# A change to a kernel

A Trainium2 kernel in Tile for eight cores. Each change is traced through the code before it is run; then its result is given, and at the end why.

## The inputs

From the reference program:

~~~python
kernel_name = 'mk_macaron_d2_jaxref_r8_83d8ac'
~~~

The reference program's inputs, by name, type and shape, before any split over the cores:

~~~text
L0_attn_x: bfloat16 [16, 512, 128]
L0_attn_Wq: bfloat16 [128, 128]
L0_attn_bq: bfloat16 [128]
L0_attn_Wk: bfloat16 [128, 128]
L0_attn_bk: bfloat16 [128]
L0_attn_Wv: bfloat16 [128, 128]
L0_attn_bv: bfloat16 [128]
L0_attn_Wo: bfloat16 [128, 128]
L0_attn_bo: bfloat16 [128]
L0_ffn_router_w: bfloat16 [128, 8]
L0_ffn_w1: bfloat16 [8, 128, 256]
L0_ffn_w3: bfloat16 [8, 128, 256]
L0_ffn_w2: bfloat16 [8, 256, 128]
L1_attn_ln_w: bfloat16 [128]
L1_attn_ln_b: bfloat16 [128]
L1_attn_W_qkv: bfloat16 [128, 384]
L1_attn_b_qkv: bfloat16 [384]
L1_attn_W_proj: bfloat16 [128, 128]
L1_attn_b_proj: bfloat16 [128]
L1_ffn_Wg: bfloat16 [128, 8]
L1_ffn_bg: bfloat16 [8]
L1_ffn_W1: bfloat16 [8, 128, 512]
L1_ffn_b1: bfloat16 [8, 512]
L1_ffn_W2: bfloat16 [8, 512, 128]
L1_ffn_b2: bfloat16 [8, 128]
~~~

## The kernel

This version passes the check below. Parts that the changes do not touch are left out, as marked.

~~~python
import concourse.bass as bass
import concourse.tile as tile
from concourse import mybir
BF = mybir.dt.bfloat16
HF = mybir.dt.float16
F32 = mybir.dt.float32
AF = mybir.ActivationFunctionType
OP = mybir.AluOpType
AX = mybir.AxisListType
P = 128
NB = 2
NT = 4
T = 512
E = 8
EPS = 1e-5
SCALE = 1.0 / (8.0 ** 0.5)
SHIFT1 = 30.0
SAFE = (1e18, 1e33)
LAGS = (0.5, 0.0, 0.3, 0.3)
URGENT = 40.0
def input_shard_spec():
    return {"L0_attn_x": (("core_a", "core_b", "hbm"), None, None)}
LAT = {"PE": 0.20, "ACT": 0.13, "DVE": 0.13, "POOL": 0.13, "SP": 2.0}
PSUM_BASE = {"mm": 0, "y": 4, "misc": 6}
class Buf:
    def __init__(self, tag=None, ap=None, shape=None, dt=None):
        self.tag, self.ap, self.shape, self.dt = tag, ap, shape, dt
        self.writers, self.readers, self.users = [], [], 0
        self.slot = None
    def __getitem__(self, k):
        return self.ap[k]
class Op:
    __slots__ = ("eng", "dur", "fn", "deps", "succ", "bufs", "prio", "left", "bias", "ready", "end", "idx", "lag", "tile")
class Graph:
    def __init__(self):
        self.ops = []
        self.bias = 0.0
    def op(self, eng, dur, fn, r=(), w=(), rw=(), after=(), lag=0.0, tile=None):
        o = Op()
        o.tile = tile
        o.lag = lag
        o.eng, o.dur, o.fn, o.bias, o.idx = eng, dur, fn, self.bias, len(self.ops)
        o.succ, o.ready, o.end = [], 0.0, None
        deps = set(after)
        for b in r:
            deps.update(b.writers)
            b.readers.append(o)
        for b in rw:
            deps.update(b.writers)
            deps.update(b.readers)
            b.writers, b.readers = [o], []
        for b in w:
            b.writers.append(o)
        o.bufs = list(dict.fromkeys(list(r) + list(w) + list(rw)))
        for b in o.bufs:
            b.users += 1
        o.deps = deps
        for d in deps:
            d.succ.append(o)
        o.left = len(deps)
        self.ops.append(o)
        return o
    def schedule(self, slots, alloc):
        for o in reversed(self.ops):
            o.prio = o.dur + max((s.prio - s.bias + (LAT.get(o.eng, 0.0) if s.eng != o.eng else 0.0) for s in o.succ), default=0.0)
            o.prio += o.bias
        free = {}
        state = {t: [0.0] * n for t, n in slots.items()}
        cand = [o for o in self.ops if o.left == 0]
        order, tiling = [], None
        def pick(b, taken=()):
            st = [None if (b.tag, i) in taken else t for i, t in enumerate(state[b.tag])]
            if b.shape == "pair":
                fit = [(max(st[i], st[i + 1]), i) for i in (0, 2) if st[i] is not None and st[i + 1] is not None]
            else:
                fit = [(t, i) for i, t in enumerate(st) if t is not None]
            return min(fit) if fit else None
        while cand:
            best = {}
            for o in cand:
                t = max(free.get(o.eng, 0.0), o.ready)
                ok, taken = True, set()
                for b in o.bufs:
                    if b.tag is not None and b.slot is None:
                        p = pick(b, taken)
                        if p is None:
                            ok = False
                            break
                        taken.add((b.tag, p[1]))
                        t = max(t, p[0])
                if not ok:
                    continue
                k = best.get(o.eng)
                if k is None or (t + 0.03 < k[0]) or (t <= k[0] + 0.03 and o.prio > k[1].prio):
                    best[o.eng] = (t, o)
            assert best, [(o.eng, o.prio, [b.tag for b in o.bufs]) for o in cand]
            t, o = min(best.values(), key=lambda x: (x[0], -x[1].prio))
            cand.remove(o)
            for b in o.bufs:
                if b.tag is not None and b.slot is None:
                    b.slot = pick(b)[1]
                    state[b.tag][b.slot] = None
                    if b.shape == "pair":
                        state[b.tag][b.slot + 1] = None
            o.end = t + o.dur
            if o.eng == "PE" and o.tile != tiling:
                o.end += 0.12
                tiling = o.tile
            free[o.eng] = o.end
            order.append((t, len(order), o))
            for b in o.bufs:
                b.users -= 1
                if b.users == 0 and b.tag is not None:
                    e = o.end + LAT.get(o.eng, 0.0)
                    state[b.tag][b.slot] = e
                    if b.shape == "pair":
                        state[b.tag][b.slot + 1] = e
            for s in o.succ:
                s.left -= 1
                s.ready = max(s.ready, o.end + s.lag + (LAT.get(o.eng, 0.0) if s.eng != o.eng or o.eng == "DVE" else 0.0))
                if s.left == 0:
                    cand.append(s)
        assert len(order) == len(self.ops), "operations left over"
        for t, _, o in sorted(order, key=lambda x: x[:2]):
            for b in o.bufs:
                if b.ap is None:
                    alloc(b)
            if o.fn is not None:
                o.fn()
        return max(o.end for o in self.ops)
def kernel(tc, ins, outs):
    nc = tc.nc
    V, S, G, PE, SY = nc.vector, nc.scalar, nc.gpsimd, nc.tensor, nc.sync
    ET = mybir.EngineType
    from contextlib import ExitStack
    ctx = ExitStack()
    with ctx:
        cp = ctx.enter_context(tc.sbuf_pool(name="consts", bufs=1))
        ps = ctx.enter_context(tc.psum_pool(name="ps", bufs=1))
        gr = Graph()
        slots = {"mm": 4, "y": 2, "misc": 2}
        sb = {}
        def tag(name, n, shape, dt):
            sb[name] = [cp.tile(shape, dt, name="%s_%d" % (name, i)) for i in range(n)]
            slots[name] = n
        for name, n, shape, dt in (
            ("st", 3, [P, NT, 6], F32), ("mv", 4, [P, NT, 2], F32), ("ve", 3, [P, NT], F32), ("rstd", 4, [P, NT], F32),
            ("nb", 3, [P, NT], F32), ("xn", 2, [P, NT, P], HF), ("xT", 4, [P, T], HF),
            ("l", 3, [P, NT, E], F32), ("m8", 3, [P, NT, E], F32), ("d", 3, [P, NT, E], F32), ("th", 3, [P, NT, E], F32),
            ("msk", 3, [P, NT, E], F32), ("den", 3, [P, NT, E], F32), ("ex", 3, [P, NT, E], F32),
            ("em", 3, [P, NT, E], F32), ("s2", 3, [P, NT], F32), ("s8", 3, [P, NT], F32), ("r2", 3, [P, NT], F32), ("wd", 3, [P, NT], F32),
            ("comb", 4, [P, NT, E], F32), ("cb", 3, [P, NT, E], HF), ("cT", 3, [P, T], HF),
            ("cbc", 8, [P, T], HF), ("xw", 10, [P, T], HF), ("sg", 10, [P, T], HF), ("h", 5, [P, T], HF),
            ("h1", 5, [P, 2, T], HF), ("QT", 2, [P, 8, T], HF), ("KT", 2, [P, T], HF), ("qa", 2, [P, T], HF),
            ("p0", 5, [P, 4, 2, 160], BF), ("p1", 5, [P, 4, T], BF), ("r", 2, [P, T], F32), ("o", 2, [P, T], F32),
            ("oT", 2, [P, T], HF), ("z", 3, [P, P], F32), ("zc", 2, [P, T], F32), ("junk", 1, [P, T], F32), ("tot", 2, [P, 2], F32), ("Vz", 2, [P, NT * 4, 160], HF),
        ):
            tag(name, n, shape, dt)
        uid = [0]
        def alloc(b):
            if b.tag in PSUM_BASE:
                shape = [P, 2, T] if b.shape == "pair" else b.shape
                key = "%s%d_%s_%s" % (b.tag, b.slot, "x".join(map(str, shape)), "h" if b.dt == HF else "b" if b.dt == BF else "f")
                b.ap = ps.tile(shape, b.dt or F32, name=key, tag=key, offset=2048 * (PSUM_BASE[b.tag] + b.slot))
            elif b.tag is not None:
                b.ap = sb[b.tag][b.slot]
        def sbuf(t):
            return Buf(t)
        def psum(t, shape, dt=F32):
            return Buf(t, shape=shape, dt=dt)
        def const(name, shape, dt):
            return Buf(None, cp.tile(shape, dt, name=name))
        def op(eng, dur, fn, **kw):
            return gr.op(eng, dur, fn, **kw)
        xb = [const("xb%d" % b, [P, NT, P], BF) for b in range(NB)]
        rw = const("rw", [P, E], BF)
        w1 = [const("w1%d" % i, [P, n, 256], BF) for i, n in enumerate((2, 6))]
        w3 = [const("w3%d" % i, [P, n, 256], BF) for i, n in enumerate((2, 6))]
        w2 = [const("w2%d" % i, [P, n, 2, P], BF) for i, n in enumerate((2, 6))]
        wraw = const("wraw", [P, 4, P], BF)
        bcols = const("bcols", [P, 6], BF)
        wqkv1 = const("wqkv1", [P, 3 * P], BF)
        wproj1 = const("wproj1", [P, P], BF)
        bob = const("bob", [P, 2, P], BF)
        b2 = const("b2", [P, P], BF)
        wgx = const("wgx", [P, E], BF)
        wgb = const("wgb", [P, E], BF)
        big = cp.tile([P, E * (1024 + 16)], BF, name="big")
        W1x = Buf(None, big[:, 0:E * 512].rearrange("p (e f) -> p e f", e=E))
        W1b = Buf(None, big[:, E * 512:E * 1024].rearrange("p (e f) -> p e f", e=E))
        W2 = const("W2", [P, E, 4, P], BF)
        def arrives(t, *bufs):
            op("DMA%d" % uid[0], t, None, w=bufs)
            uid[0] += 1
        def ldx(b):
            SY.dma_start(out=xb[b][:], in_=ins["L0_attn_x"][b].rearrange("(p t) h -> p t h", t=NT))
        ldx(0)
        SY.dma_start(out=rw[:], in_=ins["L0_ffn_router_w"][:, :])
        for i, (a, z) in enumerate(((0, 2), (2, 8))):
            SY.dma_start(out=w1[i][:], in_=ins["L0_ffn_w1"][a:z].rearrange("e h f -> h e f"))
            SY.dma_start(out=w3[i][:], in_=ins["L0_ffn_w3"][a:z].rearrange("e h f -> h e f"))
            SY.dma_start(out=w2[i][:], in_=ins["L0_ffn_w2"][a:z].rearrange("e (f c) h -> f e c h", f=P))
            if i == 0:
                ldx(1)
        for i, n in enumerate(("Wq", "Wk", "Wv", "Wo")):
            SY.dma_start(out=wraw[:, i, :], in_=ins["L0_attn_" + n][:, :])
        colsrc = [ins["L0_attn_bq"], ins["L0_attn_bv"],
                  ins["L1_attn_b_qkv"][0:128], ins["L1_attn_b_qkv"][256:384],
                  ins["L1_attn_ln_w"], ins["L1_attn_ln_b"]]
        with nc.allow_non_contiguous_dma(reason="bias columns"):
            for i, s_ in enumerate(colsrc):
                SY.dma_start(out=bcols[:, i:i + 1], in_=s_.rearrange("(p o) -> p o", o=1))
        SY.dma_start(out=bob[:, 0, :], in_=ins["L0_attn_bo"][:].partition_broadcast(P))
        SY.dma_start(out=bob[:, 1, :], in_=ins["L1_attn_b_proj"][:].partition_broadcast(P))
        SY.dma_start(out=wqkv1[:], in_=ins["L1_attn_W_qkv"][:, :])
        SY.dma_start(out=wproj1[:], in_=ins["L1_attn_W_proj"][:, :])
        arrives(2.4, xb[0])
# ... lines 218 to 225 left out
        mhalf = cp.tile([P, 8], F32, name="mhalf")
        G.memset(mhalf[:], -0.5)
        ident = cp.tile([P, P], BF, name="ident")
# ... lines 229 to 231 left out
        identh = cp.tile([P, P], HF, name="identh")
# ... lines 233 to 244 left out
        warm = cp.tile([P, T], BF, name="warm")
        V.memset(warm[:], 0.0)
        wps = ps.tile([P, T], F32, name="wps", tag="wps", offset=2048 * (PSUM_BASE["misc"] + 1))
# ... lines 248 to 255 left out
        def fill(dur, fn, *bufs):
            op("POOL", dur, fn, w=bufs, after=rst)
        for t_ in sb["Vz"]:
            S.activation(t_[:].rearrange("p a b -> p (a b)"), warm[:, 0:1].to_broadcast([P, NT * 4 * 160]), AF.Copy)
        def make_sel():
            G.affine_select(out=sel[:], in_=sel[:], compare_op=OP.not_equal, fill=1.0, base=0,
                            pattern=[[-1, E], [0, P]], channel_multiplier=1)
        def make_ones():
            G.memset(onesz[:], 0.0)
            G.memset(onesz[:].rearrange("p (s w) -> p s w", w=40)[:, :, 0:8], 1.0)
        def make_mask():
            G.memset(mask[:], 1.0)
            G.affine_select(out=mask[:], in_=mask[:], compare_op=OP.is_ge, fill=0.0, base=0,
                            pattern=[[1, 160]], channel_multiplier=-1)
            G.affine_select(out=mask[:], in_=mask[:], compare_op=OP.is_ge, fill=0.0, base=31,
                            pattern=[[-1, 160]], channel_multiplier=1)
# ... lines 272 to 275 left out
        pay = [cp.tile([P, w], BF, name="pay%d" % i) for i, w in enumerate(width)]
# ... lines 277 to 279 left out
        okr = cp.tile([P, 1], HF, name="okr")
        okf = cp.tile([P, 1], F32, name="okf")
        flag = cp.tile([1, 1], mybir.dt.int32, name="flag")
        R = {n: sb[n][0] for n in ("st", "mv", "ve", "xn", "xT", "l", "m8", "d", "msk", "ex", "em", "s2", "s8", "cb", "comb",
# ... lines 284 to 287 left out
        def redo(b):
            x = xs[b]
            nA, nB = [0], [0]
            def bank(i, shape, dt=F32):
                key = "redo%d_%s_%s" % (i, "x".join(map(str, shape)), "h" if dt == HF else "f")
                return ps.tile(shape, dt, name=key, tag=key, offset=2048 * (PSUM_BASE["misc"] + i))
# ... lines 294 to 318 left out
            def gates(wr, eps):
# ... lines 320 to 327 left out
                V.tensor_tensor(R["msk"][:], l[:], m8[:, :, 1:2].to_broadcast([P, NT, E]), OP.is_ge)
                S.activation(ex[:], d[:], AF.Exp)
                V.tensor_tensor(em[:], ex[:], R["msk"][:], OP.mult)
                V.tensor_reduce(s2[:], em[:], AX.X, OP.add)
# ... lines 332 to 381 left out
            def attn(L, wq, wk_, wv, wo):
# ... lines 383 to 403 left out
                for hd in range(16):
                    r = slice(32 * (hd // 4), 32 * (hd // 4) + 32)
                    for qt in range(NT):
# ... lines 407 to 414 left out
                        V.tensor_reduce(mx[:], sc[:], AX.X, OP.max)
                        V.tensor_scalar(mx[:], mx[:], -SCALE, None, OP.mult)
                        S.activation(p[:], sc[:], AF.Exp, bias=mx[:], scale=SCALE, accum_out=R["ve"][:, 0:1])
                        V.reciprocal(R["ve"][:, 0:1], R["ve"][:, 0:1])
                        V.tensor_scalar(p[:], p[:], R["ve"][:, 0:1], None, OP.mult)
# ... lines 420 to 462 left out
        def mm1(out, lhsT, rhs, start=True, stop=True, **kw):
            PE.matmul(out, lhsT, rhs, start=start, stop=stop, **kw)
        rst = []
        def urgent(f):
            def g(*a, **k):
                gr.bias, old = URGENT, gr.bias
                r = f(*a, **k)
                gr.bias = old
                return r
            return g
# ... lines 473 to 475 left out
            def f():
                for t in range(NT):
                    V.bn_stats(st[:, t, :], x[:, t, :])
            op("DVE", 0.81, f, r=[x], w=[st])
            def f():
                for t in range(NT):
                    V.bn_aggr(mv[:, t, :], st[:, t, :])
                V.tensor_scalar(ve[:], mv[:, :, 1], EPS, None, OP.add)
# ... lines 484 to 504 left out
            def f():
                for t in range(NT):
                    PE.transpose(tp[:, t, :], xn[:, t, :], identh[:])
            op("PE", 0.30, f, r=[xn], w=[tp])
            def f():
                o, i = (xT[:].rearrange("h (p t) -> h t p", t=NT), tp[:]) if natural else \
                    (xT[:], tp[:].rearrange("p t q -> p (t q)"))
                if act:
                    S.activation(o, i, AF.Copy)
                else:
                    V.tensor_copy(o, i)
            op("ACT" if act else "DVE", 0.48 if act else 0.6 if natural else 0.33, f, r=[tp], w=[xT])
            return xT
        def transposed(cb, cT):
            ctp = psum("misc", [E, NT, P], HF)
            def f():
                for t in range(NT):
                    PE.transpose(ctp[:, t, :], cb[:, t, :], identh[:])
            op("PE", 0.30, f, r=[cb], w=[ctp])
            op("DVE", 0.33, lambda: V.tensor_copy(cT[0:E, :], ctp[:].rearrange("p t q -> p (t q)")), r=[ctp], w=[cT])
        @urgent
        def route2(xT, wr, exp):
            lp = psum("misc", [P, NT, E])
            m8, dm, th, k1, k2, wl, wd, cb, cT = (sbuf(n) for n in ("m8", "s2", "s8", "msk", "em", "r2", "wd", "cb", "cT"))
            def f():
                for t in range(NT):
                    mm1(lp[:, t, :], xT[:, t * P:(t + 1) * P], wr[:])
            op("PE", 0.1, f, r=[xT, wr], w=[lp])
            def f():
                for t in range(NT):
                    V.max(m8[:, t, :], lp[:, t, :])
                V.tensor_tensor(dm[:], m8[:, :, 1], m8[:, :, 0], OP.subtract)
            op("DVE", 0.5, f, r=[lp], w=[m8, dm])
            ae = op("ACT", 0.12, lambda: S.activation(th[:], dm[:], AF.Exp) if exp else
                    S.activation(th[:], dm[:], AF.Tanh, scale=0.5), r=[dm], w=[th])
            def f():
                V.tensor_tensor(k1[:], lp[:], m8[:, :, 0:1].to_broadcast([P, NT, E]), OP.is_ge)
                V.tensor_tensor(k2[:], lp[:], m8[:, :, 1:2].to_broadcast([P, NT, E]), OP.is_ge)
            op("DVE", 0.2, f, r=[lp, m8], w=[k1, k2])
            def f():
                if exp:
                    V.tensor_scalar(wl[:], th[:], 1.0, None, OP.add)
                    V.reciprocal(wd[:], wl[:])
                    V.tensor_scalar(wl[:], wd[:], -0.5, 0.5, OP.mult, OP.add)
                    V.tensor_scalar(wd[:], wd[:], -0.5, None, OP.add)
                else:
                    V.tensor_scalar(wl[:], th[:], 0.25, 0.25, OP.mult, OP.add)
                    V.tensor_scalar(wd[:], th[:], -0.5, None, OP.mult)
            op("DVE", 0.6 if exp else 0.15, f, r=[th], w=[wl, wd])
            def f():
                V.tensor_tensor(k2[:], k2[:], wl[:].unsqueeze(2).to_broadcast([P, NT, E]), OP.mult)
                V.tensor_tensor(k1[:], k1[:], wd[:].unsqueeze(2).to_broadcast([P, NT, E]), OP.mult)
                V.tensor_tensor(cb[:], k1[:], k2[:], OP.add)
# ... lines 558 to 561 left out
        def route(xT, wr, eps):
# ... lines 563 to 565 left out
            def f():
                for t in range(NT):
                    mm1(lp[:, t, :], xT[:, t * P:(t + 1) * P], wr[:])
            op("PE", 0.1, f, r=[xT, wr], w=[lp])
            def f():
                V.tensor_copy(l[:], lp[:])
                for t in range(NT):
                    V.max(m8[:, t, :], l[:, t, :])
            op("DVE", 0.55, f, r=[lp], w=[l, m8])
            def f():
                V.tensor_tensor(d[:], l[:], m8[:, :, 0:1].to_broadcast([P, NT, E]), OP.subtract)
                V.tensor_tensor(msk[:], l[:], m8[:, :, 1:2].to_broadcast([P, NT, E]), OP.is_ge)
            op("DVE", 0.2, f, r=[l, m8], w=[d, msk])
            op("ACT", 0.12, lambda: S.activation(th[:], d[:], AF.Tanh, scale=0.5), r=[d], w=[th])
            def f():
                V.tensor_scalar(den[:], th[:], -1.0, 1.0, OP.mult, OP.add)
                V.reciprocal(den[:], den[:])
            op("DVE", 0.5, f, r=[th], w=[den])
            def f():
                V.scalar_tensor_tensor(ex[:], th[:], 1.0, den[:], OP.add, OP.mult)
                V.tensor_tensor(em[:], ex[:], msk[:], OP.mult)
                V.tensor_reduce(s2[:], em[:], AX.X, OP.add)
                if eps:
                    V.tensor_reduce(s8[:], ex[:], AX.X, OP.add)
                    V.scalar_tensor_tensor(s2[:], s8[:], eps, s2[:], OP.mult, OP.add)
            op("DVE", 1.0 if eps else 0.6, f, r=[msk, th, den], w=[em, s2, ex] + ([s8] if eps else []))
            def f():
                V.reciprocal(r2[:], s2[:])
                V.scalar_tensor_tensor(comb[:], em[:], 0.5, r2[:].unsqueeze(2).to_broadcast([P, NT, E]),
                                       OP.mult, OP.mult)
                V.tensor_copy(cb[:], comb[:])
# ... lines 597 to 606 left out
                    op("DVE", 0.33, lambda: V.tensor_tensor(xw[:], cbc[:], xT[:], OP.mult), r=[cbc, xT], w=[xw])
                else:
                    op("POOL", 1.11, lambda: G.tensor_tensor(xw[:], cbc[:], xT[:], OP.mult), r=[cbc, xT], w=[xw])
                return xw
            bc = psum("misc", [P, T])
            op("PE", 0.27, lambda: mm1(bc[:], sel[:, e, :], cT[:]), r=[sel, cT], w=[bc], after=after)
            if e < 2:
                op("DVE", 0.6, lambda: V.tensor_tensor(xw[:], bc[:], xT[:], OP.mult), r=[bc, xT], w=[xw])
            else:
                cbc = sbuf("cbc")
                op("ACT", 0.48, lambda: S.activation(cbc[:], bc[:], AF.Copy), r=[bc], w=[cbc])
                op("POOL", 1.11, lambda: G.tensor_tensor(xw[:], cbc[:], xT[:], OP.mult), r=[cbc, xT], w=[xw])
            return xw
        def wsel(w, e):
            return (w[0], e) if e < 2 else (w[1], e - 2)
        drams = []
        def ffn0_head(x, act, exp):
            mv, rs = stats(x)
            xT = normT(x, mv, rs, act=act)
            cT, early = route2(xT, rw, exp)
            return xT, cT, early
        def ffn0(x, xout, act, tab):
            xT, cT, _ = ffn0_head(x, act, False)
            if not act:
                wb = psum("y", [P, T])
                for i in range(16):
                    op("PE", 0.22, lambda: mm1(wb[:], warm[:, 0:P], warm[:]), w=[wb], after=xT.writers)
            return ffn0_body(x, xout, tab, xT, cT, E, 2 if act else 9)
        def ffn0_body(x, xout, tab, xT, cT, near=2, ahead=2):
            cD = None
            if near < E:
                cD = Buf(None, nc.dram_tensor("gates%d" % len(drams), [E, T], HF))
                drams.append(cD)
                op("SP", 0.3, lambda: SY.dma_start(out=cD[:, :], in_=cT[0:E, :]), r=[cT], w=[cD])
            y = psum("y", [P, NT, P])
            n = [0]
            acts, gs, us, ds = [], [], [], []
            for e in range(E):
                xw = gate(xT, cT, cD, e, ds[2 * e - 12:2 * e - 11] if e >= 6 else [], near)
                (a1, e_), (a3, _), (a2, _) = wsel(w1, e), wsel(w3, e), wsel(w2, e)
                for fc in range(2):
                    g, u, sg, h = psum("mm", [P, T]), psum("mm", [P, T]), sbuf("sg"), sbuf("h")
                    gs.append(op("PE", 0.27, lambda a1=a1, e_=e_, fc=fc, g=g: mm1(
                        g[:], a1[:, e_].rearrange("h (f c) -> h c f", c=2)[:, fc, :], xT[:]), r=[a1, xT], w=[g],
                        after=gs[-1:] + us[-ahead:1 - ahead] + tab[1]))
                    acts.append(op("ACT", 0.48, lambda g=g, sg=sg: S.activation(sg[:], g[:], AF.Silu), r=[g], w=[sg],
                                   after=tab[0]))
                    us.append(op("PE", 0.27, lambda a3=a3, e_=e_, fc=fc, u=u, xw=xw: mm1(
                        u[:], a3[:, e_].rearrange("h (f c) -> h c f", c=2)[:, fc, :], xw[:]), r=[a3, xw], w=[u],
                        after=us[-1:]))
                    op("DVE", 0.6, lambda u=u, sg=sg, h=h: V.tensor_tensor(h[:], u[:], sg[:], OP.mult), r=[u, sg], w=[h])
                    def down(a2=a2, e_=e_, fc=fc, h=h):
                        for t in range(NT):
                            mm1(y[:, t, :], h[:, t * P:(t + 1) * P], a2[:, e_, fc, :],
                                start=n[0] == 0, stop=n[0] >= 4 * (2 * E - 1), skip_group_check=True)
                            n[0] += 1
                    ds.append(op("PE", 0.27, down, r=[h, a2], w=[y], after=ds[-1:], lag=LAGS[2]))
            op("DVE", 0.6, lambda: V.tensor_tensor(xout[:], y[:], x[:], OP.add), r=[y] + ([x] if x is not xout else []),
               rw=[xout])
            return acts
        def ffn1(x, tab, outs_=None, first=(), parts=((0, NT),)):
            mv, rs = stats(x)
            xT = normT(x, mv, rs, const1=True)
            comb, cT = route(xT, wgh, 1e-8)
            yb = psum("misc", [P, NT, P])
            def f():
                for t in range(NT):
                    mm1(yb[:, t, :], cT[:, t * P:(t + 1) * P], b2[:])
            op("PE", 0.27, f, r=[cT, b2], w=[yb])
            op("DVE", 0.6, lambda: V.tensor_tensor(x[:], yb[:], x[:], OP.add), r=[yb], rw=[x])
            acts, gs, ds = [], list(first), []
            for part, p0, tiles, e in ((i, p0, n_, e) for i, (p0, n_) in enumerate(parts) for e in range(E)):
                y = psum("y", [P, NT, P])
                n = [0]
                units = max(tiles // 2, 1)
                nc_ = 4 // units
                cols = slice(p0 * P, (p0 + tiles) * P)
                one = tiles == 1
                for fh in range(units):
                    g, h = psum("mm", [P, T] if one else "pair"), sbuf("h1")
                    def f(e=e, fh=fh, g=g, nc_=nc_, cols=cols, one=one):
                        gv = g[:].rearrange("p (k n) -> p k n", k=4) if one else \
                            g[:].rearrange("p b (k n) -> p (b k) n", k=nc_ // 2)
                        for c in range(nc_):
                            mm1(gv[:, c, :], W1[e][:].rearrange("h (f c) -> h c f", c=4)[:, fh * nc_ + c, :],
                                xT[:, cols])
                    gs.append(op("PE", 0.27 if one else 0.53, f, r=[W1[e], xT], w=[g], after=gs[-1:] + tab[1]))
                    acts.append(op("ACT", 0.48 if one else 0.9, lambda g=g, h=h, one=one: S.activation(
                        h[:, 0, :] if one else h[:], g[:], AF.Gelu_apprx_tanh), r=[g], w=[h], after=tab[0]))
                    def down(e=e, fh=fh, h=h, y=y, n=n, nc_=nc_, units=units, tiles=tiles, one=one):
                        hv = h[:, 0, :].rearrange("p (k n) -> p k n", k=4) if one else \
                            h[:].rearrange("p b (k n) -> p (b k) n", k=nc_ // 2)
                        for t in range(tiles):
                            for c in range(nc_):
                                mm1(y[:, t, :], hv[:, c, t * P:(t + 1) * P], W2[:, e, fh * nc_ + c, :],
                                    start=n[0] == 0, stop=fh == units - 1 and c == nc_ - 1, skip_group_check=True)
                                n[0] += 1
                    ds.append(op("PE", 0.27 if one else 0.54, down, r=[h, W2], w=[y], after=ds[-1:], lag=LAGS[3]))
                last = outs_ is not None and e == E - 1
                dst = x
                if last:
                    dst = outs_[part]
                def f(e=e, y=y, p0=p0, dst=dst, tiles=tiles):
                    for t in range(tiles):
                        V.scalar_tensor_tensor(dst[:, t, :] if dst is not x else x[:, p0 + t, :], y[:, t, :],
                                               comb[:, p0 + t, e:e + 1], x[:, p0 + t, :], OP.mult, OP.add)
                op("DVE", 0.26 * tiles, f, r=[y, comb] + ([x] if last else []), rw=[dst])
            return acts, gs
        @urgent
        def qkv(zT, wq, wk_, wv, L, act):
            QT, KT, qa, Vz = sbuf("QT"), sbuf("KT"), sbuf("qa"), sbuf("Vz")
            qp, kp, vp = psum("misc", [P, T]), psum("misc", [P, T]), psum("misc", [P, NT, P])
            op("PE", 0.27, lambda: mm1(qp[:], wq[:], zT[:]), r=[wq, zT], w=[qp])
            op("DVE", 0.66, lambda: V.tensor_scalar(qa[:], qp[:], bt[:, 2 * L:2 * L + 1], None, OP.add), r=[qp, bt], w=[qa])
            op("PE", 0.27, lambda: mm1(kp[:], wk_[:], zT[:]), r=[wk_, zT], w=[kp])
            def copy(o, i):
                if act:
                    S.activation(o, i, AF.Copy)
                else:
                    V.tensor_copy(o, i)
            ce, cd = ("ACT", 0.48) if act else ("DVE", 0.6)
            op(ce, cd, lambda: copy(KT[:], kp[:]), r=[kp], w=[KT])
            for s in range(8 if L else 4):
                m = s if L else 8 + s
                op("DVE", 0.26, lambda s=s, m=m: V.tensor_scalar(QT[:, s, :], qa[:], ms[:, m:m + 1], None, OP.mult),
                   r=[qa, ms], w=[QT])
            def f():
                for t in range(NT):
                    mm1(vp[:, t, :], zT[:, t * P:(t + 1) * P], wv[:])
            op("PE", 0.27, f, r=[zT, wv], w=[vp])
            op(ce, cd, lambda: copy(Vz[:].rearrange("p t (s w) -> p (t s) w", w=40)[:, :, 0:8],
                                    vp[:].rearrange("p t (h d) -> p (t h) d", d=8)), r=[vp] + Vzero, w=[Vz])
            return QT, KT, Vz
        def av(acc, lhs, s, kt, rhs, cols, first, last):
            for j in range(4):
                mm1(acc[32 * j:32 * j + 32, cols], lhs(kt * 4 + j, s), rhs(j), start=first, stop=last,
                    skip_group_check=True)
        def ones_l(kj, s):
            return onesz[:, 32 * s:32 * s + 32]
        @urgent
        def proj(O, Z, wo, x, natural, act, chk):
            r, oT, junk, tot, (b, L) = sbuf("r"), sbuf("oT"), sbuf("junk"), sbuf("tot"), chk
            if L == 0:
                lz = sbuf("zc")
                la = op("ACT", 0.48, lambda: S.activation(lz[:], Z[:], AF.Ln), r=[Z], w=[lz])
                lb = op("ACT", 0.55, lambda: S.activation(r[:], lz[:], AF.Exp, scale=-1.0, accum_out=tot[:, 0:1]),
                        r=[lz], w=[r, tot])
                lc = op("ACT", 0.6, lambda: S.activation(junk[:], Z[:], AF.Copy, accum_out=tot[:, 1:2]), r=[Z], w=[junk, tot])
                oe = op("DVE", 0.6, lambda: V.tensor_tensor(oT[:], O[:], r[:], OP.mult), r=[O, r], w=[oT])
                op("DVE", 0.1, lambda: V.tensor_scalar(okb[b][:, L:L + 1], tot[:, 0:1], tot[:, 1:2], SAFE[L], OP.add, OP.is_lt),
                   r=[tot], w=[okb[b]])
                project(oT, wo, x, natural)
                return [oe, lc], [la, lb, lc]
            o, zc = sbuf("o"), sbuf("zc")
            oe = op("ACT" if act else "DVE", 0.48 if act else 0.6, lambda: S.activation(o[:], O[:], AF.Copy) if act else
                    V.tensor_copy(o[:], O[:]), r=[O], w=[o])
            ze = op("DVE", 0.6, lambda: V.tensor_copy(zc[:], Z[:]), r=[Z], w=[zc])
            for i in range(4):
                c = slice(i * P, i * P + P)
                op("DVE", 0.87, lambda c=c: V.reciprocal(r[:, c], zc[:, c]), r=[zc], w=[r])
                op("DVE", 0.2, lambda c=c: V.tensor_tensor(oT[:, c], o[:, c], r[:, c], OP.mult), r=[o, r], w=[oT])
            op("DVE", 0.63, lambda: V.scalar_tensor_tensor(junk[:], zc[:], 1.0, r[:], OP.mult, OP.add, accum_out=tot[:, 0:1]),
               r=[zc, r], w=[junk, tot])
            op("DVE", 0.1, lambda: V.tensor_scalar(okb[b][:, L:L + 1], tot[:, 0:1], SAFE[L], None, OP.is_lt), r=[tot], w=[okb[b]])
            project(oT, wo, x, natural)
            return [oe, ze], []
        @urgent
        def project(oT, wo, x, natural):
            y = psum("misc", [P, NT, P])
            def f():
                for t in range(NT):
                    l = oT[:].rearrange("c (p t) -> c t p", t=NT)[:, t, :] if natural else oT[:, t * P:(t + 1) * P]
                    mm1(y[:, t, :], l, wo[:])
            op("PE", 0.27, f, r=[oT, wo], w=[y])
            op("DVE", 0.6, lambda: V.tensor_tensor(x[:], y[:], x[:], OP.add), r=[y], rw=[x])
        def attn0(x, act, tab, prev, b):
            mv, rs = stats(x)
            zT = normT(x, mv, rs, natural=True, act=act)
            QT, KT, Vz = qkv(zT, wq0, wk0, wv0, 0, act)
            op("POOL", 1.22, lambda: G.tensor_tensor(x[:], x[:], bout[:, 0:1, :].to_broadcast([P, NT, P]), OP.add),
               r=[bout], rw=[x])
            O, Z = psum("y", [P, T]), psum("y", [P, T])
            acts, ss, avs, n = [], [], [], [0]
            for s in range(4):
                for kp in range(2):
                    Pb = sbuf("p0")
                    ws = (160, 160 if kp == 0 else 128)
                    w_ = sum(ws)
                    masked = []
                    for jj in range(2):
                        g = psum("mm", "pair")
                        def f(s=s, kp=kp, jj=jj, g=g, ws=ws):
                            for kk in range(2):
                                kt = kp * 2 + kk
                                for c in range(2):
                                    r = slice(64 * c + 32 * jj, 64 * c + 32 * jj + 32)
                                    mm1(g[:, c, kk * 160:kk * 160 + ws[kk]], KT[r, kt * P:(kt + 1) * P],
                                        QT[r, s, kt * P:kt * P + ws[kk]])
                        ss.append(op("PE", 0.17, f, r=[KT, QT], w=[g], after=ss[-1:] + tab[1], tile=32))
                        ex = op("ACT", 0.57 if kp == 0 else 0.53, lambda jj=jj, g=g, Pb=Pb, w_=w_: S.activation(
                            Pb[:, jj::2].rearrange("p j k q -> p j (k q)")[:, :, 0:w_], g[:, :, 0:w_], AF.Exp, scale=SCALE),
                            r=[g], w=[Pb], after=tab[0])
                        acts.append(ex)
                        def f(eng, kp=kp, jj=jj, Pb=Pb, ws=ws, s=s):
                            if kp == 0:
                                d = Pb[:, jj::2]
                                eng.tensor_tensor(d, d, mask[:].unsqueeze(1).unsqueeze(1).to_broadcast([P, 2, 2, 160]),
                                                OP.mult)
                            else:
                                for kk in range(2):
                                    d = Pb[:, jj::2, kk, 0:ws[kk]]
                                    eng.tensor_tensor(d, d, mask[:, 0:ws[kk]].unsqueeze(1).to_broadcast([P, 2, ws[kk]]),
                                                    OP.mult)
                        if False:
                            masked.append(op("POOL", 1.4, lambda f=f: f(G), r=[mask], after=[ex]))
                        else:
                            masked.append(op("DVE", 0.41, lambda f=f: f(V), r=[mask], after=[ex]))
                        masked[-1].bufs.append(Pb)
                        Pb.users += 1
                    def f(s=s, kp=kp, Pb=Pb, ws=ws):
                        a = n[0] == 0
                        n[0] += 1
                        for acc, lhs in ((O, lambda kj, s: Vz[:, kj, 32 * s:32 * s + 32]), (Z, ones_l)):
                            for kk in range(2):
                                kt = kp * 2 + kk
                                av(acc, lhs, s, kt, lambda j: Pb[:, j, kk, 0:ws[kk]],
                                   slice(kt * P, kt * P + ws[kk]), a and kk == 0, n[0] == 8 and kk == 1)
                    avs.append(op("PE", 0.5 if kp == 0 else 0.46, f, r=[Pb, Vz, onesz], w=[O, Z], after=masked + prev + avs[-1:],
                                  lag=LAGS[0], tile=128))
            prev, la = proj(O, Z, wo0, x, True, act, (b, 0))
            return acts + la, prev
        def attn1(x, tab, prev, b):
            mv, rs = stats(x)
            vz, rs2, r12 = sbuf("ve"), sbuf("rstd"), sbuf("rstd")
            def f():
                V.tensor_tensor(vz[:], rs[:], rs[:], OP.mult)
                V.tensor_tensor(vz[:], vz[:], mv[:, :, 1], OP.mult)
                V.tensor_scalar(vz[:], vz[:], EPS, None, OP.add)
            op("DVE", 0.6, f, r=[mv, rs], w=[vz])
            op("POOL", 0.98, lambda: G.tensor_tensor(rs2[:], vz[:], mhalf[:, 0:NT], OP.pow), r=[vz], w=[rs2])
            op("DVE", 0.07, lambda: V.tensor_tensor(r12[:], rs2[:], rs[:], OP.mult), r=[rs2, rs], w=[r12])
            zT = normT(x, mv, r12)
            QT, KT, Vz = qkv(zT, wq1, wk1, wv1, 1, False)
            for t in range(NT):
                z = sbuf("z")
                op("DVE", 0.25, lambda t=t, z=z: V.tensor_scalar(z[:], x[:, t, :], mv[:, t, 0:1], rs[:, t:t + 1],
                                                                 OP.subtract, OP.mult), r=[x, mv, rs], w=[z])
                def f(t=t, z=z):
                    G.tensor_tensor(z[:], z[:], bout[:, 1, :], OP.add)
                    G.tensor_tensor(x[:, t, :], x[:, t, :], z[:], OP.add)
                op("POOL", 0.8, f, r=[bout, z], rw=[x])
            O, Z = psum("y", [P, T]), psum("y", [P, T])
            acts, ss, avs, n = [], [], [], [0]
            for s in range(4):
                for kt in range(NT):
                    Pb = sbuf("p1")
                    for jj in range(2):
                        g = psum("mm", "pair")
                        def f(s=s, kt=kt, jj=jj, g=g):
                            for c in range(2):
                                r = slice(64 * c, 64 * c + 64)
                                mm1(g[:, c, :], KT[r, kt * P:(kt + 1) * P], QT[r, 4 * jj + s, :])
                        ss.append(op("PE", 0.27, f, r=[KT, QT], w=[g], after=ss[-1:] + tab[1], tile=64))
                        acts.append(op("ACT", 0.9, lambda jj=jj, g=g, Pb=Pb: S.activation(
                            Pb[:, jj::2, :], g[:], AF.Exp, bias=-SHIFT1, scale=SCALE), r=[g], w=[Pb], after=tab[0]))
                    def f(s=s, kt=kt, Pb=Pb):
                        a = n[0] == 0
                        n[0] += 1
                        for acc, lhs in ((O, lambda kj, s: Vz[:, kj, 32 * s:32 * s + 32]), (Z, ones_l)):
                            av(acc, lhs, s, kt, lambda j: Pb[:, j, :], slice(0, T), a, n[0] == 16)
                    avs.append(op("PE", 0.53, f, r=[Pb, Vz, onesz], w=[O, Z], after=prev + avs[-1:], lag=LAGS[1], tile=128))
            prev, _ = proj(O, Z, wproj1, x, False, False, (b, 1))
            return acts, prev
        def prep():
            def f():
                V.tensor_reduce(ms[:, 0:8], ident[:].rearrange("p (j s d) -> p s j d", s=8, d=8), AX.XY, OP.add)
                V.tensor_tensor(ms[:, 8:12], ms[:, 0:4], ms[:, 4:8], OP.add)
            op("DVE", 0.4, f, w=[ms])
            tpw = psum("misc", [P, 4, P], BF)
            def f():
                for i in range(4):
                    PE.transpose(tpw[:, i, :], wraw[:, i, :], ident[:])
            op("PE", 0.3, f, r=[wraw], w=[tpw])
            for i, dst in ((0, wq0), (1, wk0), (2, wv0), (3, wo0)):
                op("ACT", 0.16, lambda i=i, dst=dst: S.activation(dst[:], tpw[:, i, :], AF.Copy), r=[tpw], w=[dst])
            op("DVE", 0.07, lambda: V.tensor_copy(bc32[:], bcols[:]), r=[bcols], w=[bc32])
            lb = psum("misc", [P, 2])
            def f():
                for i in range(2):
                    mm1(lb[:, i:i + 1], wqkv1[:, 2 * i * P:(2 * i + 1) * P], bcols[:, 5:6])
            op("PE", 0.1, f, r=[wqkv1, bcols], w=[lb])
            def f():
                V.tensor_tensor(bt[:, 2:4], lb[:], bc32[:, 2:4], OP.add)
                V.tensor_copy(bt[:, 0:2], bc32[:, 0:2])
                V.tensor_copy(btb[:], bt[:])
            op("DVE", 0.4, f, r=[lb, bc32], w=[bt, btb])
            for i, dst in ((0, wq1), (1, wk1), (2, wv1)):
                op("DVE", 0.16, lambda i=i, dst=dst: V.tensor_scalar(dst[:], wqkv1[:, i * P:(i + 1) * P], bc32[:, 4:5],
                                                                     None, OP.mult), r=[wqkv1, bc32], w=[dst])
            po = psum("misc", [P, 2, P])
            def f():
                mm1(po[:, 0, :], btb[:, 1:2].to_broadcast([P, P]), wo0[:])
                mm1(po[:, 1, :], btb[:, 3:4].to_broadcast([P, P]), wproj1[:])
            op("PE", 0.15, f, r=[btb, wo0, wproj1], w=[po])
            op("DVE", 0.34, lambda: V.tensor_tensor(bout[:], po[:], bob[:], OP.add), r=[po, bob], w=[bout])
        def prep_late(after):
            op("POOL", 0.1, lambda: G.tensor_tensor(wgh[:], wgx[:], wgb[:], OP.subtract), r=[wgx, wgb], w=[wgh])
            for e in range(E):
                op("POOL", 1.11, lambda e=e: G.tensor_tensor(W1[e][:], W1x[:, e], W1b[:, e], OP.subtract),
                   r=[W1x, W1b], w=[W1[e]], after=after)
        xs = [const("xs%d" % b, [P, NT, P], F32) for b in range(NB)]
        every, at = [], 0
        for w in width:
            every.append(big[:, at:at + 8 * w].rearrange("p (r f) -> p r f", r=8))
            at += 8 * w
        out = outs[0]
        def send(i, queue):
            b, a, n = pieces[i]
            with tc.collective(replica_groups=[list(range(8))], shared_outs=[every[i]], sems=1) as cc:
                (recv,) = cc.sems
                cc.remote_dma_broadcast_einops(every[i], pay[i][:], remote_sem=recv, repeat="R p f -> S p R f")
                cc.wait_inc(recv, 16, acquire=[every[i]])
            for r in range(0, 8, 2):
                queue.dma_start(out=out[:].rearrange("(r b) (p t) h -> b p r t h", b=NB, t=NT)[b, :, r:r + 2, a:a + n],
                                in_=every[i][:, r:r + 2, 0:n * P].rearrange("p r (t h) -> p r t h", t=n))
        def table(acts, fn=None):
            over = op("NONE", 0.0, None, after=acts)
            return [op("ACT", 1.28, fn, after=[over])], [over]
        tab, prev, gs = ([], []), [], []
        for k in range(6):
            if k == 2:
                continue
            acts, p2 = [], prev
            for b in range(NB):
                x = xs[b]
                if k == 0:
                    acts += ffn0(xb[b], x, b == 1, tab)
                    if b == 1:
                        gates_done = [o for o in gr.ops if o.eng == "POOL"][-1:]
                        fill(0.3, make_ones, onesz)
                        fill(0.8, make_mask, mask)
                        prep()
                        prep_late(gates_done)
                elif k == 1:
                    a, p2 = attn0(x, True, tab, p2, b)
                    acts += a
                elif k == 3:
                    acts += ffn1(x, tab)[0]
                elif k == 4:
                    a, p2 = attn1(x, tab, p2, b)
                    acts += a
                else:
                    mine = [i for i, p_ in enumerate(pieces) if p_[0] == b]
                    gs = ffn1(x, tab, [ob[i] for i in mine], gs[-1:], [pieces[i][1:] for i in mine])[1]
                    for i in mine:
                        snd = op("POOL", 1.0, lambda i=i: send(i, SY), r=[ob[i]] + (okb if i == 0 else []))
                        op("OUT%d" % i, 9.0 * sum(p_[2] for p_ in pieces[i + 1:]) / 2 + 1, None, after=[snd])
            prev = p2
            if k == 0:
                tab = table(acts, lambda: S.preload_act_table_set("natural_log_exp_and_others"))
            elif k == 1:
                heads = [ffn0_head(xs[b], True, b == 0) for b in range(NB)]
                tab = table(acts + heads[0][-1])
                acts = []
                for b in range(NB):
                    acts += ffn0_body(xs[b], xs[b], tab, *heads[b][:-1])
                tab = table(acts)
            elif k < 5:
                tab = table(acts)
        with tc.manual_schedule(engines={ET.PE, ET.Activation, ET.DVE, ET.Pool, ET.SP}):
            gr.schedule(slots, alloc)
            V.tensor_reduce(okf[:], every[0][:, :, 512:516], AX.XY, OP.add)
            V.tensor_copy(okr[:], okf[:])
            cnt = ps.tile([1, 1], F32, name="cnt", tag="cnt", offset=2048 * PSUM_BASE["misc"])
            mm1(cnt[:], okr[:], ones1[:])
            V.tensor_scalar(flag[:], cnt[:], 32.0 * P - 0.5, None, OP.is_lt)
            v = nc.values_load(flag[:], min_val=0, max_val=1)
            with tc.If(v != 0, preferred_fallthrough_block=False):
                for b in range(NB):
                    redo(b)
                for i in range(len(pieces)):
                    send(i, S)
~~~

## The check

Each version is built for the chip and then run in the instruction-level simulator with its race detector on. The run must end, and the outputs must be finite and agree with the reference within bounds. A version can fail by a data race, a semaphore race, a deadlock, NaN or inf, wrong values, a read of memory that it has not written, or a refusal by the build. The simulator fills memory that was never written with NaN and refuses most reads of bytes that still belong to an earlier tile. Tile gives a tile its slot at its first write; tiles of one tag take their slots in the order in which the code first writes them, while other ready work may be reordered; a deadlock over slots is found when the kernel is built.

## Change 1, to the kernel above

~~~diff
--- before.py
+++ after.py
@@ -14,6 +14,7 @@
 E = 8
 EPS = 1e-5
 SCALE = 1.0 / (8.0 ** 0.5)
+SHIFT0 = 20.0
 SHIFT1 = 30.0
 SAFE = (1e18, 1e33)
 LAGS = (0.5, 0.0, 0.3, 0.3)
@@ -804,7 +805,7 @@
                                         QT[r, s, kt * P:kt * P + ws[kk]])
                         ss.append(op("PE", 0.17, f, r=[KT, QT], w=[g], after=ss[-1:] + tab[1], tile=32))
                         ex = op("ACT", 0.57 if kp == 0 else 0.53, lambda jj=jj, g=g, Pb=Pb, w_=w_: S.activation(
-                            Pb[:, jj::2].rearrange("p j k q -> p j (k q)")[:, :, 0:w_], g[:, :, 0:w_], AF.Exp, scale=SCALE),
+                            Pb[:, jj::2].rearrange("p j k q -> p j (k q)")[:, :, 0:w_], g[:, :, 0:w_], AF.Exp, bias=-SHIFT0, scale=SCALE),
                             r=[g], w=[Pb], after=tab[0])
                         acts.append(ex)
                         def f(eng, kp=kp, jj=jj, Pb=Pb, ws=ws, s=s):
~~~

### Trace

1. The diff, hunk by hunk.
 - Hunk 1 adds the module constant `SHIFT0 = 20.0`. It touches no buffer.
 - Hunk 2 adds `bias=-SHIFT0` to the `AF.Exp` activation in `attn0`. That instruction reads `g` (PSUM pair, tag `mm`) and writes `Pb` (tag `p0`, BF). Shapes, slots, dependencies and durations stay as they were.

2. Name and operand. `SHIFT0` is bound at module level before `kernel` runs, so the lambda finds it. Is a float bias of -20.0 legal on ScalarE? The Trainium skill's page on activation LUTs says that scale and bias are immediates or `[128,1]` pointers. `attn1` issues the same form, `AF.Exp, bias=-SHIFT1, scale=SCALE`, with -30.0. If the builder needs a constant tile per value, the line that would provide one is not printed, and -20.0 would be a new value. This stays a small residual risk that no printed line confirms.

3. Order and hazards. The activation is the same op with `r=[g], w=[Pb]`, placed by the same durations. First trip: s=0, kp=0, jj=0 writes `Pb[:, 0::2]` over 320 columns. A middle trip, s=2, kp=0, jj=1, writes `Pb[:, 1::2]`. Last: s=3, kp=1, jj=1 writes 288 columns. The mask op follows through `after=[ex]`, and the `av` matmuls follow through `masked`. No tile operand visible to the graph is added, so the schedule is identical and no wait moves.

4. Does the factor cancel? Each probability becomes exp(SCALE·s)·e^-20, with e^-20 about 2.06e-9. `O` sums `Pb` against `Vz`, and `Z` sums the same `Pb` against `ones_l`, in the same loop and with the same columns. Both carry the factor. `proj` forms `oT = O * r` with r = exp(-ln Z), so the factor divides out. All eight activations per batch, 4 s × 2 kp × 2 jj = 16 to be exact, take the same constant; no part of a row is left unshifted.

5. Precision of `Pb`. Its dtype is BF, whose exponent range is that of fp32, so 2e-9 is far above the subnormals, and relative rounding is unchanged in kind. Had `p0` been HF the values would have vanished, but the tag line reads `("p0", 5, [P, 4, 2, 160], BF)`. The mask multiplies by 0 or 1. PSUM sums are fp32, and `Vz` in HF is not scaled.

6. Can Z become zero, making Ln infinite? The mask keeps query minus key in 0..31. Query 0 has one key, itself, so Z is about e^(s-20); later queries have up to 32. For moderate scores Z lies between about 2e-9 and 1e-7, giving ln Z near -20 to -16. `onesz` has ones at columns 40k..40k+7, so slices 32s fill partitions 8s..8s+7 of each 32-row group; over s=0..3 every row gets its sum.

7. The reciprocal by `AF.Exp, scale=-1.0`: r reaches about 4.9e8 into an F32 tile `r`. `lz`, `junk` and `tot` are F32 too. An absolute rounding error of ln near 20 is about 1e-6, so r is off by about 1e-6 relative, below HF rounding of `oT`. That closes the reciprocal.

8. Does the guard now misfire? `tot[:, 0:1]` sums 512 values of r: at most about 2.5e11 for scores near zero. `tot[:, 1:2]` sums Z and shrinks. The test adds both and compares with `SAFE[0]` = 1e18. A row would need r near 1e18, meaning ln Z near -41, so a dominant score under about -21. Moderate scores stay clear. Should it fire, `redo(b)` runs with its own max-subtracted softmax, which the shift does not touch; its body is only partly printed.

9. Activation tables: Exp is still the function, so the set made active by `preload_act_table_set("natural_log_exp_and_others")` still covers Exp, Ln and Copy.

10. Weighing. No ordering fault appears and the arithmetic cancels in a dtype wide enough for it. The riskiest new access is the -20.0 bias operand itself; the printed `bias=-SHIFT1` shows the form is legal, while whether this particular value needs registering is not visible. The forecast is a pass, with a build refusal as the main alternative.

Verdict before the run: it passes the check (chance of passing: 70 in 100).

### Result

The version passed the check.

## Why change 1 passed

A near version produced NaN or inf:

~~~text
concourse.bass_interp.WorkerFailure: Worker process crashed during simulation: 1 (exit code 1), 2 (exit code 1), 3 (exit code 1), 4 (exit code 1), 5 (exit code 1), 6 (exit code 1), 7 (exit code 1), 8 (exit code 1)
Worker 1 raised bass_rust.NonfiniteError: dt.float32@mm0_128x2x512_f_903_set:[[1024, 128], [512, 2], [1, 320]]_acted has 81920 nonfinite elements, 100%
(The other workers' errors are in this exception's `raised`, and on stderr.)
~~~

From that version to this one:

~~~diff
--- before.py
+++ after.py
@@ -15,4 +15,5 @@
 EPS = 1e-5
 SCALE = 1.0 / (8.0 ** 0.5)
+SHIFT0 = 20.0
 SHIFT1 = 30.0
 SAFE = (1e18, 1e33)
@@ -805,5 +806,5 @@
                         ss.append(op("PE", 0.17, f, r=[KT, QT], w=[g], after=ss[-1:] + tab[1], tile=32))
                         ex = op("ACT", 0.57 if kp == 0 else 0.53, lambda jj=jj, g=g, Pb=Pb, w_=w_: S.activation(
-                            Pb[:, jj::2].rearrange("p j k q -> p j (k q)")[:, :, 0:w_], g[:, :, 0:w_], AF.Exp, bias=120.0, scale=SCALE),
+                            Pb[:, jj::2].rearrange("p j k q -> p j (k q)")[:, :, 0:w_], g[:, :, 0:w_], AF.Exp, bias=-SHIFT0, scale=SCALE),
                             r=[g], w=[Pb], after=tab[0])
                         acts.append(ex)
~~~

The constant cancels because both accumulators are built from the same `Pb`: the loop `for acc, lhs in ((O, ...), (Z, ones_l))` feeds `Pb[:, j, kk, 0:ws[kk]]` to `O` and to `Z`, and `proj` multiplies `O` by exp(-ln Z). Every exp in `attn0` takes the same bias, so e^-20 divides out. That is arithmetic in the code.

The place most likely to break was range. fp32 and the `BF` of `("p0", 5, [P, 4, 2, 160], BF)` end near e^88.7 above and, for normal values, near e^-87.3 below. With -20.0, moderate scores stay well inside both ends. The guard adds a partition's 512 values of r to its 512 values of Z and compares the total with `SAFE[0]`, 1e18 or about e^41. At the low end it trips with one ln Z near -41, or with all 512 near -35.

The near version wrote `bias=120.0`. The exponent then passes 88.7 for every scaled score above about -31, and the run reports 81920 nonfinite elements, 100%, in an fp32 tile named `mm0_128x2x512_f..._acted`: 128 × 2 × 320, exactly the `g[:, :, 0:w_]` of a `kp == 0` pass. So the activation's result overflowed before any division could cancel the factor. `-SHIFT0` keeps that result finite.

On a chip. No chip run of this version is shown, and a pass in the simulator leaves that open.

The trace in hindsight. Steps 4 and 5 decided it: the factor is common to `O` and `Z`, and BF holds it. Step 4 miscounts: "All eight activations per batch", corrected in the same sentence to 16, which 4 s × 2 kp × 2 jj gives. Step 8's bound holds for scores near zero: 512 × 4.85e8 is about 2.5e11, and ln Z near -41 matches 1e18 for a single value of r. The step misses that the 512 values add up, so that ln Z near -35 in all of them would also do, and that a large sum of Z trips the test too. Step 6's "between about 2e-9 and 1e-7" is right for scores near zero (32 × 2.06e-9 is 6.6e-8). Step 7 counts only the rounding of ln: the Trainium skill's page on activation LUTs measures exp itself off by up to 165 ULP on [1,2), about 2e-5 relative, which is more than the step's 1e-6 but still below HF rounding. The open doubt of step 2, whether -20.0 needs registering with the builder, is settled by the pass: the build took it. Whether the guard's If arm ran is not shown by the result.

To carry over. When a constant bias is added inside a softmax exp, check that numerator and denominator read the same shifted tile, and that the shifted exponent stays within the output's range and any guard on the sums.
